# A change to a kernel

A Trainium2 kernel in raw Bass. Each change is traced through the code before it is run; then its result is given, and at the end why.

## The inputs

From the reference program:

~~~python
kernel_name = 'mk_macaron_d1_jaxref_r8_90f93d'
~~~

The reference program's inputs, by name, type and shape:

~~~text
L0_attn_input_sequence: float32 [4, 1024, 128]
L0_attn_Wk: float32 [128, 128]
L0_attn_bk: float32 [128]
L0_attn_gk: float32 [128]
L0_attn_betak: float32 [128]
L0_attn_Wq: float32 [128, 128]
L0_attn_bq: float32 [128]
L0_attn_gq: float32 [128]
L0_attn_betaq: float32 [128]
L0_attn_Wv: float32 [128, 128]
L0_attn_bv: float32 [128]
L0_attn_gv: float32 [128]
L0_attn_betav: float32 [128]
L0_ffn_wqkv: float32 [2, 128, 1536]
L0_ffn_q_scale: float32 [2, 64]
L0_ffn_k_scale: float32 [2, 64]
L0_ffn_wo: float32 [2, 512, 128]
L0_ffn_ln_g: float32 [2, 128]
L0_ffn_ln_b: float32 [2, 128]
L0_ffn_w1: float32 [2, 128, 682]
L0_ffn_b1: float32 [2, 682]
L0_ffn_w2: float32 [2, 341, 128]
L0_ffn_b2: float32 [2, 128]
~~~

## The kernel

This version passes the check below. Parts that the changes do not touch are left out, as marked.

~~~python
from contextlib import ExitStack
import numpy as np
import concourse.bass as bass
from concourse import mybir
ALU = mybir.AluOpType
ACT = mybir.ActivationFunctionType
AX = mybir.AxisListType.X
F32 = mybir.dt.float32
BF16 = mybir.dt.bfloat16
F32R = mybir.dt.float32r
P = 128
DIM = 128
HEADS = 8
DH = 64
WIN = 64
INNER = HEADS * DH
HID = DIM * 4 * 2 // 3
DEPTH = 2
SEQS = 4
SLEN = 1024
TILES = SLEN // P
ITERS = DEPTH * SEQS
NT = ITERS * TILES
PAIRS = HEADS // 2
CH = [(0, 128), (128, 128), (256, HID - 256)]
EPS = 1e-5
QK_SCALE = float(DH) ** 0.5
HALF = TILES // 2
# ... lines 29 to 31 left out
KQV, LN_OUT, LN_IN = 0, 3 * TILES, 4 * TILES
SLOTS = 5 * TILES
class Tile:
    def __init__(self, c, stack):
        self.c = c
        self.i = c % TILES
        self.first = stack * NT
    def count(self, back=0, every=1, unit=1):
        return ((self.c - back + self.first) // every + 1) * unit
    def loads(self):
        return self.c // TILES // SEQS + (self.first // NT * DEPTH + 1)
# ... lines 43 to 49 stand in the diff
            return Tile(c, stack) if 0 <= c < NT else None
        return f
    def burst_of(g):
        if (g - BURST) % TILES or g < BURST:
            return None
# ... lines 55 to 60 stand in the diff
    rope_d = nc.dram_tensor("rope_d", [DEPTH, P, TILES, 2, 2, DH], F32, kind="Internal").ap()
    qkv_d = nc.dram_tensor("qkv_d", [DEPTH, P, 2, 3 * INNER], F32, kind="Internal").ap()
    w1_d = nc.dram_tensor("w1_d", [DEPTH, P, 2, 2 * HID], F32, kind="Internal").ap()
    mid = nc.dram_tensor("mid", [SEQS, SLEN, DIM], F32, kind="Internal").ap()
    with ExitStack() as ctx:
        def sb(name, shape, dt=F32):
            return ctx.enter_context(nc.sbuf_tensor(name, shape, dt))
        def ps(name, cols):
            return ctx.enter_context(nc.psum_tensor(name, [P, cols], F32))
        def sem(name):
            return ctx.enter_context(nc.semaphore(name))
        def sems(name, n):
            return [sem(f"{name}{k}") for k in range(n)]
# ... lines 74 to 77 left out
        zeros = sb("zeros", [P, DIM])
        mhalf = sb("mhalf", [P, HEADS])
        epsilon = sb("epsilon", [P, HEADS])
# ... lines 81 to 92 left out
        w_kqv = sb("w_kqv", [P, 3, DIM])
        b_kqv = sb("b_kqv", [P, 3 * DIM])
        kq_gb = sb("kq_gb", [P, 4])
        v_gb = sb("v_gb", [P, 2, DIM])
        x_att = sb("x_att", [P, TILES, DIM])
        x_mid = sb("x_mid", [P, TILES, DIM])
        x_b2 = sb("x_b2", [P, TILES, DIM])
        x_new = sb("x_new", [P, TILES, DIM])
        h = sb("h", [P, 4, DIM])
        hT = sb("hT", [P, 2, 2, P])
        sq = sb("sq", [P, 2 * INNER])
# ... lines 104 to 107 left out
        rope_c = sb("rope_c", [P, 2 * INNER])
        rope_s = sb("rope_s", [P, 2 * INNER])
        q_r = sb("q_r", [P, 2, INNER])
        k_a = sb("k_a", [P, INNER])
        k_r = sb("k_r", [P, 2, INNER])
        qT = sb("qT", [P, 2, PAIRS, P])
        kT = sb("kT", [P, PAIRS, 4, WIN])
# ... lines 115 to 117 left out
        shift = sb("shift", [P, 2, HEADS])
        probs = sb("probs", [P, 2, HEADS, P])
        rsums = sb("rsums", [P, 2, HEADS])
        pT = sb("pT", [P, HEADS, P])
# ... lines 122 to 128 left out
        h2n = sb("h2n", [P, 2, DIM])
        h2T = sb("h2T", [P, 2, SLEN])
        gelu = sb("gelu", [P, 2, HALF * P])
# ... lines 132 to 144 stand in the diff
        QK = ps("QK", 1024)
        VB = ps("VB", 512)
        SC = ps("SC", 1024)
        TO = ps("TO", 1536)
        TT, OB = TO[:, 0:1024], TO[:, 1024:1536]
        s_w = sem("s_w")
        s_zero = sem("s_zero")
# ... lines 152 to 161 left out
        s_rope = sems("s_rope", TILES)
# ... lines 163 to 200 left out
        s_h2 = sems("s_h2", 4)
# ... lines 202 to 212 left out
        s_w2 = sem("s_w2")
        s_xn = sem("s_xn")
# ... lines 215 to 247 stand in the diff
        half_step = (x_att, x_mid, x_b2, sq)
        y_in = gelu[:].rearrange("p a (t c) -> p (a t) c", c=DIM)
        rope_raw = probs[:].rearrange("p b h k -> p (b h k)")
        staged = act2[:].rearrange("p a b c -> p (a b c)")
# ... lines 252 to 256 left out
        rope_of = [(rope[:, 0:HALF].rearrange("p t a b d -> p t (a b d)"),
                    rope[:, HALF:TILES].rearrange("p t a b d -> p t (a b d)")),
                   tuple(buf[:].rearrange("p (t m) -> p t m", m=4 * DH) for buf in (rope_c, rope_s))]
        qkv_of = [(w_qkv[:, 0, :], w_qkv[:, 1, :]),
                  (own_cols[:, third:2 * third], prev_cols[:, 2 * INNER + third:2 * INNER + 2 * third])]
# ... lines 262 to 267 stand in the diff
            for k, (a, b) in enumerate(((0, 0), (0, 1), (1, 0))):
                last = mm(dst, fr(left(a)), fr(right(b)), start=(k == 0), stop=(k == 2))
            return last
        def flat(buf):
            return buf[:].rearrange("p t c -> p (t c)") if len(buf.shape) == 3 else buf[:]
        def tokens(buf):
            return buf[:] if len(buf.shape) == 3 else buf[:].rearrange("p (t c) -> p t c", t=TILES)
        def banks(k):
            src = TT if k % 2 == 0 else QK
# ... lines 277 to 282 left out
        def rows(ap):
            return ap.rearrange("(t p) c -> p t c", p=P)
# ... lines 285 to 287 left out
        def _(sp):
# ... lines 289 to 329 left out
            def moves(tile):
# ... lines 331 to 335 left out
                if t := tile(WO):
                    i, k = t.i, t.i % 4
                    need(sp, s_xm, t.count())
                    sp.dma_start(h2[:, k, 0:64], x_mid[:, i, 0:64]).then_inc(s_h2[k], 16)
                    sp.dma_start(h2[1:128, k, 64:128], x_mid[0:127, i, 64:128]).then_inc(s_h2[k], 16)
                    before = x_mid[127:128, i - 1, 64:128] if i else zeros[0:1, 0:64]
                    sp.dma_start(h2[0:1, k, 64:128], before).then_inc(s_h2[k], 16)
            def store(l, s, n):
                for half in range(2):
                    need(sp, s_xn, n * 2 + (half + 1))
                    a, b = half * HALF, (half + 1) * HALF
                    sp.dma_start(rows(stream[l + 1, s, 1 + a * P:1 + b * P, :]), x_new[:, a:b, :]).then_inc(s_st, 16)
            def stack(k):
                first = k * ITERS
                def iteration(n, at=(), after_burst=None):
                    l, s = divmod(n, SEQS)
                    for j in range(TILES):
                        def tile(skew):
                            c = n * TILES + j - skew
# ... lines 355 to 360 stand in the diff
                                do()
                        moves(tile)
                        if j == BURST - TILES and n:
                            lb, sb_ = divmod(n - 1, SEQS)
                            store(lb, sb_, n - 1 + first)
                            if after_burst:
                                after_burst()
                def wait_tile(s_, n, unit=1):
                    need(sp, s_, (n + k * NT + 1) * unit)
                if k == 0:
                    load_wo(0)
                    for s in range(SEQS):
                        sp.wait_ge(g_y, s + 1)
                        sp.dma_start(rows(stream[0, s, 1:, :]), arrived[s][:]).then_inc(g_sto, 16)
                    sp.wait_ge(s_lo, 4)
                    store_tables(1)
                    sp.wait_ge(s_w, N_CONST)
                    sp.wait_ge(s_b1, 1)
# ... lines 379 to 385 stand in the diff
                    sp.wait_ge(s_ffnw, 96 - 15)
                    store_tables(0)
                for n in range(1, SEQS - 1):
                    iteration(n)
# ... lines 390 to 403 left out
                iteration(SEQS, [(0, rope_after(5)), (1, rope_after(6)), (2, after_qkv), (2, rope_after(7)), (6, after_wo)],
                          lambda: load_ffn(1))
                for n in range(SEQS + 1, ITERS):
                    iteration(n)
                for g in range(NT, LAST + 1):
                    moves(lambda skew: Tile(g - skew, k) if 0 <= g - skew < NT else None)
                store(1, SEQS - 1, first + ITERS - 1)
# ... lines 411 to 447 stand in the diff
            def transpose(dst, src):
                return nc.tensor.transpose(dst, src, ident[:])
            pe.wait_ge(s_w, N_CONST)
            pe.wait_ge(s_cast, 2)
            for l in range(DEPTH):
                for g in range(2):
                    for c, (at, n) in enumerate(CH):
# ... lines 455 to 459 left out
            def probs_transposed(t, half):
                pe.wait_ge(s_p, t.count(unit=2) + (half - 1))
# ... lines 462 to 485 left out
            def step(stack):
# ... lines 487 to 572 left out
            def ffn(tile, n):
                last_in = tile(FFN_IN)
                pe.wait_ge(s_ffnw, last_in.loads() * 96 - 15)
                def w1_pair(k):
                    half, c = divmod(k, 3)
                    at, m = CH[c]
# ... lines 579 to 586 left out
                    for dst, col in ((g, HID + at), (a, at)):
                        product(mm, dst[0:m], lambda x: w_1[:, x, col:col + m],
                                lambda x: h2T[:, x, half * 512:half * 512 + 512]).then_inc(s_w1, 1)
                def w2_half(half):
                    dst = VB if half == 0 else OB
                    pe.wait_ge(s_act2, n * 6 + (3 * half + 3))
# ... lines 593 to 597 left out
                    for q in range(HALF):
                        for c, (at, m) in enumerate(CH):
                            last = mm(dst[:, q * DIM:q * DIM + DIM], act2[0:m, half, c, q * P:q * P + P],
# ... lines 601 to 603 left out
                    w1_pair(k)
                w2_half(0)
# ... lines 606 to 659 stand in the diff
            v = nc.vector
            v.memset(zeros[:], 0.0).then_inc(s_zero, 1)
            v.memset(v_prev[:, 0, :], 0.0).then_inc(s_zero, 1)
# ... lines 663 to 677 stand in the diff
                    last = v.tensor_scalar(dst[:, k, :], src[:, k, :], mv_g[:, m, 0:1], rs_g[:, m:m + 1],
                                           ALU.subtract, ALU.mult)
                return last
            dve.wait_ge(s_zero, ZEROED)
            for s in range(SEQS):
                dve.wait_ge(g_in[s], 16)
# ... lines 684 to 691 stand in the diff
            dve.wait_ge(s_w, N_CONST)
            v.tensor_copy(ident_b[:], ident[:]).then_inc(s_cast, 1)
            v.tensor_copy(mask_b[:], mask_f[:]).then_inc(s_cast, 1)
            def rotation(l, i, n):
                at = i % HALF
                return v.tensor_tensor(rope_of[l][i // HALF][:, at:at + n], rope_raw.rearrange("p (t m) -> p t m", t=TILES)[:, i:i + n],
                                       gains[:, l].rearrange("p a b d -> p (a b d)").unsqueeze(1).to_broadcast([P, n, 4 * DH]),
                                       ALU.mult)
            for l in (1, 0):
                if l:
                    for i in (0, HALF):
                        rotation(l, i, HALF).then_inc(s_lo, 1)
# ... lines 704 to 720 left out
            def highest(t, half):
                dve.wait_ge(s_s, t.count())
                v.tensor_reduce(top[:, t.i % 2, 4 * half:4 * half + 4],
                                SC[:, half * 512:half * 512 + 512].rearrange("q (h k) -> q h k", h=4),
                                AX, ALU.max).then_inc(s_mx, 1)
            def shifted(t, half):
                hd = slice(4 * half, 4 * half + 4)
                dve.wait_ge(s_mx, t.count(unit=2) + (half - 1))
                v.scalar_tensor_tensor(out=shift[:, t.i % 2, hd], in0=top[:, t.i % 2, hd], scalar=-1.0,
                                       in1=qgain[:, t.i % 2, :].rearrange("p (c e) -> p e c", e=2)[:, half], op0=ALU.mult, op1=ALU.mult).then_inc(s_sh, 1)
            def clipped(t):
# ... lines 732 to 734 left out
                need(dve, s_qg, t.count(back=2))
                v.tensor_scalar(clip2[:, b, 0:8], norm2[:, b, 0:8], 1e-24, QK_SCALE ** -2,
                                ALU.max, ALU.mult).then_inc(s_cl, 1)
            def step(tile, burst, before):
                if before is not None:
# ... lines 740 to 745 stand in the diff
                        v.tensor_tensor(x_new[:, half * HALF:half * HALF + HALF, :], src,
                                        x_b2[:, half * HALF:half * HALF + HALF, :], ALU.add).then_inc(s_xn, 1)
# ... lines 748 to 753 left out
                if t := tile(WO):
# ... lines 755 to 758 left out
                    v.tensor_tensor(x_mid[:, i, :], OB[:, 0:DIM], x_att[:, i, :], ALU.add).then_inc(s_xm, 1)
# ... lines 760 to 762 left out
                if t := tile(QKV):
# ... lines 764 to 767 left out
                    for m, signal in ((0, s_q), (1, s_k)):
                        dve.wait_ge(signal, t.count())
                        src = qk(QK[:, :])[:, m]
# ... lines 771 to 806 left out
                if t := tile(TH):
# ... lines 808 to 812 left out
                    v.tensor_tensor(fr(hT[:, b, 1, :]), VB[:, 0:P], hT[:, b, 0, :], ALU.subtract).then_inc(s_hl, 1)
                if t := tile(FFN_IN):
                    dve.wait_ge(s_h2T, t.count())
                    own = slice(t.i * P, t.i * P + P)
                    v.tensor_tensor(fr(h2T[:, 1, own]), VB[:, P:2 * P], h2T[:, 0, own], ALU.subtract).then_inc(s_h2l, 1)
                if burst is not None:
                    n = burst
                    for k in range(6):
                        half, c = divmod(k, 3)
# ... lines 822 to 824 left out
                        v.scalar_tensor_tensor(out=act2[0:m, half, c, :], in0=banks(k)[0][0:m], scalar=b_1[0:m, c:c + 1],
                                               in1=gelu[0:m, k % 2, :], op0=ALU.add, op1=ALU.mult).then_inc(s_act2, 1)
            dve.wait_ge(s_tab, 6 * 16)
            dve.wait_ge(s_qkvw, 1)
# ... lines 829 to 899 stand in the diff
                v.scalar_tensor_tensor(out=flat(kept[s]), in0=flat(half_step[s]), scalar=0.5, in1=flat(kept[s]),
                                       op0=ALU.mult, op1=ALU.add).then_inc(g_x2, 1)
        @block.scalar
        def _(act):
            def copy(dst, src):
                return nc.scalar.activation(dst, src, ACT.Copy)
            def exponentials(t, half):
                b = t.i % 2
                act.wait_ge(s_sh, t.count(unit=2) + (half - 1))
                for hd in range(4 * half, 4 * half + 4):
                    last = nc.scalar.activation(probs[:, b, hd, :], SC[:, hd * P:hd * P + P], ACT.Exp,
                                                bias=shift[:, b, hd:hd + 1], scale=qgain[:, b, hd % 4 * 2 + half:hd % 4 * 2 + half + 1])
                last.then_inc(s_p, 1)
            def step(tile, burst, before):
# ... lines 914 to 952 left out
                if t := tile(ATT):
                    act.wait_ge(s_to, t.count())
                    need(act, s_y, t.count(back=1))
                    copy(oT[:], OB[:].rearrange("d (c t) -> d c t", c=PAIRS)).then_inc(s_oT, 1)
                if burst is not None:
                    n = burst
                    for k in range(6):
# ... lines 960 to 964 left out
                        nc.scalar.activation(gelu[0:m, k % 2, :], banks(k)[1][0:m], ACT.Gelu,
                                             bias=b_1[0:m, 3 + c:4 + c]).then_inc(s_gelu, 1)
            act.wait_ge(s_w, N_CONST)
            for l in (1, 0):
                copy(fr(qkv_of[l][0]), qkv_raw[l]).then_inc(s_hi, 1)
                act.wait_ge(s_fold, 1)
                copy(fr(w1_of[l][0]), w_1ln[:, l, :]).then_inc(s_hi, 1)
            act.wait_ge(s_tab, 6 * 16)
            act.wait_ge(s_zero, ZEROED)
# ... lines 974 to 1004 stand in the diff
            pool.wait_ge(s_zero, ZEROED)
            def rstd(slot, lot):
                own = slice(slot, slot + TILES)
                pool.wait_ge(g_mv, lot)
                g.tensor_tensor(ve_g[:, own], mv_g[:, own, 1], epsilon[:, 0:TILES], ALU.add).then_inc(g_ve, 1)
                pool.wait_ge(g_ve, lot)
                g.tensor_tensor(rs_g[:, own], ve_g[:, own], mhalf[:, 0:TILES], ALU.pow).then_inc(g_rs, 1)
# ... lines 1012 to 1017 left out
            def step(tile, burst, before):
                if t := tile(FFN_IN):
                    i, b = t.i, t.i % 2
                    need(pool, s_mv2, t.count())
                    g.tensor_tensor(ve2[:, b, :], mv2[:, b, 1:2], epsilon[:, 0:1], ALU.add).then_inc(s_ve2, 1)
# ... lines 1023 to 1030 left out
                if t := tile(QKV + 1):
                    b = t.i % 2
                    pool.wait_ge(s_cl, t.count(unit=2) - 1)
                    g.tensor_tensor(rnorm[:, b, :], clip2[:, b, 8:16], mhalf[:, 0:8], ALU.pow).then_inc(s_rn, 1)
# ... lines 1035 to 1037 left out
                    g.tensor_tensor(k_r[:, b, :].rearrange("p (h d) -> p h d", h=HEADS),
                                    k_a[:].rearrange("p (h d) -> p h d", h=HEADS),
                                    rnorm[:, b, :].unsqueeze(2).to_broadcast([P, HEADS, DH]), ALU.mult).then_inc(s_kr, 1)
                    pool.wait_ge(s_cl, t.count(unit=2))
                    need(pool, s_p, t.count(back=2, unit=2))
                    g.tensor_tensor(qgain[:, b, :], clip2[:, b, 0:8], mhalf[:, 0:8], ALU.pow).then_inc(s_qg, 1)
                if t := tile(QKV):
                    b = t.i % 2
                    pool.wait_ge(s_rot, t.count())
                    need(pool, s_tqk, t.count(back=2, unit=2))
                    g.tensor_tensor(q_r[:, b, :], rope_c[:, 0:512], rope_s[:, 0:512], ALU.add).then_inc(s_qr, 1)
                    need(pool, s_kr, t.count(back=1))
# ... lines 1050 to 1071 stand in the diff
    half_idx = np.arange(0, DH, 2, dtype=f)
    inv_freq = (f(1.0) / np.power(f(10000.0), half_idx / f(DH))).astype(f)
# ... lines 1074 to 1077 left out
    scale = np.power(base[None, :], power[:, None]).astype(f)
# ... lines 1079 to 1087 left out
    own, prev = (c <= r), (c >= r)
# ... lines 1089 to 1094 left out
    return (np.ascontiguousarray(rope), np.ascontiguousarray(mask), np.eye(P, dtype=f))
# ... lines 1096 to 1124 left out
~~~

## The check

Each version is built for the chip and then run in the instruction-level simulator with its race detector on. The run must end, and the outputs must be finite and agree with the reference within bounds. A version can fail by a data race, a semaphore race, a deadlock, NaN or inf, wrong values, a read of memory that it has not written, or a refusal by the build. The simulator fills memory that was never written with NaN and refuses most reads of bytes that still belong to an earlier tile. The race detector takes semaphore waits and drains, with what follows from them, as order. Queue order serves between TensorE's matmuls and transposes, except in the row-tile case below; on another engine it does not order a compute instruction's write after an earlier compute instruction's read, whatever the distance. It also counts as data races, when nothing orders them, two engines on one PSUM bank and 32-partition quadrant, reads included; two matmuls from different row tiles of one tiling mode into one bank and quadrant; and two Pool instructions in which different Q7 cores both read or both write the same 16 partitions, the cores being counted from each operand's start partition. A wait on an engine's compute instruction covers its earlier compute instructions. Most reads of SBUF or PSUM bytes last written under another tensor's name are refused, padding included.

## Change 1, to the kernel above

~~~diff
--- before.py
+++ after.py
@@ -43,7 +43,7 @@
 def need(eng, sem, count):
     if count > 0:
         eng.wait_ge(sem, count)
-def pipeline(step, stack):
+def pipeline(step, stack, after_two=None):
     def tile_of(g):
         def f(skew):
             c = g - skew
@@ -55,6 +55,15 @@
         return (g - BURST) // TILES + stack * ITERS
     for g in range(LAST + 2):
         step(tile_of(g), burst_of(g), burst_of(g - 1))
+        if g == 1 and after_two:
+            after_two()
+AHEAD = TILES + 1
+ROWS = SEQS * TILES
+def row(g):
+    return (g, *divmod(g, TILES)) if 0 <= g < ROWS else None
+def prepared(g, j):
+    s, r = divmod(g + AHEAD - j, TILES)
+    return s if r == 0 and 0 <= s < SEQS else None
 def build(nc, x_in, w_attn, b_attn, kq_gain, v_gain, wqkv, qk_gain, wo_in, ln_gb, w1_in, b1_in, w2_in,
           b2_in, rope_in, mask_in, ident_in, out):
     stream = nc.dram_tensor("stream", [DEPTH + 1, SEQS, SLEN + 1, DIM], F32, kind="Internal").ap()
@@ -132,13 +141,16 @@
         act2 = sb("act2", [P, 2, 3, HALF * P])
         v_g = sb("v_g", [P, TILES, DIM])
         x_2 = sb("x_2", [P, TILES, DIM])
+        x_2b = sb("x_2b", [P, TILES, DIM])
         pT2 = sb("pT2", [P, TILES, P])
         st_g = sb("st_g", [P, SLOTS, 6])
         mv_g = sb("mv_g", [P, SLOTS, 2])
         ve_g = sb("ve_g", [P, SLOTS])
         rs_g = sb("rs_g", [P, SLOTS])
+        mn_g = sb("mn_g", [P, SLOTS])
+        nb_g = sb("nb_g", [P, SLOTS])
+        minus = sb("minus", [P, TILES])
         fence = sb("fence", [P, 1])
-        mx_g = sb("mx_g", [P, 2])
         nm_g = sb("nm_g", [P, 2])
         sm_g = sb("sm_g", [P, 2])
         rl_g = sb("rl_g", [P, 2])
@@ -215,33 +227,48 @@
         s_st = sem("s_st")
         g_in = sems("g_in", SEQS)
         g_fin = sems("g_fin", SEQS)
-        g_ld = sem("g_ld")
-        g_x1 = sem("g_x1")
         g_st = sem("g_st")
         g_mv = sem("g_mv")
         g_ve = sem("g_ve")
         g_rs = sem("g_rs")
         g_y = sem("g_y")
+        g_sto = sem("g_sto")
+        g_ld = sem("g_ld")
+        g_x1 = sem("g_x1")
+        g_sti = sem("g_sti")
+        g_mvi = sem("g_mvi")
+        g_rsi = sem("g_rsi")
+        g_nbi = sem("g_nbi")
+        g_yn = sem("g_yn")
         g_xy = sem("g_xy")
         g_ty = sem("g_ty")
         g_yT = sem("g_yT")
         g_pr = sem("g_pr")
         g_z = sem("g_z")
+        g_stk = sem("g_stk")
+        g_mvk = sem("g_mvk")
+        g_rsk = sem("g_rsk")
+        g_nbk = sem("g_nbk")
         g_zn = sem("g_zn")
-        g_vg = sem("g_vg")
         g_tk = sem("g_tk")
         g_kT = sem("g_kT")
+        g_vg = sem("g_vg")
         g_s = sem("g_s")
-        g_mx = sem("g_mx")
         g_nm = sem("g_nm")
         g_p = sem("g_p")
         g_tp = sem("g_tp")
-        g_pTv = sem("g_pTv")
-        g_pTa = sem("g_pTa")
+        g_pT = sem("g_pT")
         g_o = sem("g_o")
         g_rl = sem("g_rl")
         g_x2 = sem("g_x2")
-        g_sto = sem("g_sto")
+        g_sto2 = sem("g_sto2")
+        g_mvo = sem("g_mvo")
+        g_rso = sem("g_rso")
+        g_nbo = sem("g_nbo")
+        g_on = sem("g_on")
+        g_mid = sems("g_mid", SEQS)
+        g_new = sems("g_new", SEQS)
+        g_out = sem("g_out")
         block = ctx.enter_context(nc.Block())
         arrived = (x_att, x_mid, x_b2, x_2)
         kept = (v_g, x_2, pT2, pT)
@@ -262,6 +289,11 @@
         w1_of = [(w_1[:, 0, :], w_1[:, 1, :]),
                  tuple(buf[:].rearrange("p b n -> p (b n)")[:, 0:2 * HID] for buf in (q_r, k_r))]
         y_T = q_r[:].rearrange("p b n -> p (b n)")
+        z = act2[:].rearrange("p a b c -> p (a b c)").rearrange("p (i m) -> p i m", i=TILES)
+        k_T = (rope_c[:], kT[:].rearrange("d c s k -> d (c s k)"))
+        q_T = (rope_s[:], sq[:])
+        v_n = (v_g[:], qT[:].rearrange("p b c t -> p (b c t)").rearrange("p (t c) -> p t c", c=DIM))
+        x_o = (x_2, x_2b)
         def fr(ap):
             return ap.bitcast(F32R)
         def product(mm, dst, left, right):
@@ -355,6 +387,8 @@
                             return Tile(c, k) if 0 <= c < NT else None
                         if j == 0 and l > 0:
                             need(sp, s_st, (first - 1 + n) * 32 + 16)
+                        if j == 0 and l == 0 and k == 1:
+                            sp.wait_ge(g_new[s], 16)
                         loads(tile(0), l, s)
                         for when, do in at:
                             if when == j:
@@ -379,7 +413,13 @@
                     load_ffn(0, whole=False)
                     sp.wait_ge(g_sto, 16 * SEQS)
                     sp.wait_ge(s_st, 16)
-                iteration(0)
+                def last_of_attention():
+                    attention_stores(SEQS - 1)
+                    sp.wait_ge(g_o, ROWS)
+                    for s in range(SEQS - 1):
+                        sp.wait_ge(g_mid[s], 16)
+                        sp.dma_start(tokens(kept[s]), rows(mid[s])).then_inc(g_fin[s], 16)
+                iteration(0, [(2, last_of_attention)] if k else ())
                 if k == 0:
                     sp.wait_ge(s_rope[TILES - 1], 1)
                     sp.wait_ge(s_qkvw, 1)
@@ -411,37 +451,34 @@
             stack(0)
             stack_done(sp, 0)
             def attention_loads(s):
+                need(sp, g_x1, s)
                 sp.dma_start(x_att[:], rows(x_in[s])).then_inc(g_ld, 16)
                 sp.dma_start(x_b2[:], rows(stream[DEPTH, s, 1:, :])).then_inc(g_ld, 16)
-            def attention(s, more):
-                if more:
-                    sp.wait_ge(g_x1, s + 1)
-                    attention_loads(s + 1)
+            def attention_stores(s):
                 sp.wait_ge(g_x2, (s + 1) * TILES)
-                sp.dma_start(rows(mid[s]), x_2[:]).then_inc(g_sto, 16)
-                sp.wait_ge(g_y, s * 2 + (SEQS + 2))
-                sp.dma_start(rows(stream[0, s, 1:, :]), x_new[:]).then_inc(g_sto, 16)
+                sp.dma_start(rows(mid[s]), x_o[s % 2][:]).then_inc(g_mid[s], 16)
+                sp.wait_ge(g_on, s + 1)
+                sp.dma_start(rows(stream[0, s, 1:, :]), x_new[:]).then_inc(g_new[s], 16)
             attention_loads(0)
             load_qkv(0)
             load_wo(0)
             for i in range(TILES):
                 load_rope(0, i)
             load_ffn(0)
-            with sp.Fori(0, SEQS - 1) as s:
-                attention(s, True)
-            attention(SEQS - 1, False)
-            sp.wait_ge(g_sto, SEQS * 3 * 16)
+            for s in range(1, SEQS):
+                attention_loads(s)
             for s in range(SEQS - 1):
-                sp.dma_start(tokens(kept[s]), rows(mid[s])).then_inc(g_fin[s], 16)
+                attention_stores(s)
+            sp.wait_ge(g_x1, SEQS)
             stack(1)
             stack_done(sp, 1)
             sp.dma_start(tokens(kept[SEQS - 1]), rows(mid[SEQS - 1])).then_inc(g_fin[SEQS - 1], 16)
             for s in range(SEQS):
                 sp.dma_start(tokens(half_step[s]), rows(stream[DEPTH, s, 1:, :])).then_inc(g_fin[s], 16)
             for s in range(SEQS):
-                sp.wait_ge(g_x2, SEQS * TILES + s + 1)
-                sp.dma_start(rows(out[s]), tokens(kept[s])).then_inc(g_sto, 16)
-            sp.wait_ge(g_sto, SEQS * 4 * 16)
+                sp.wait_ge(g_x2, ROWS + s + 1)
+                sp.dma_start(rows(out[s]), tokens(kept[s])).then_inc(g_out, 16)
+            sp.wait_ge(g_out, SEQS * 16)
         @block.tensor
         def _(pe):
             mm = nc.tensor.matmul
@@ -606,54 +643,90 @@
                 w2_half(1)
             pipeline(step(0), 0)
             stack_done(pe, 0)
-            with pe.Fori(0, SEQS) as s:
-                pe.wait_ge(g_y, s * 2 + (SEQS + 1))
-                for i in range(TILES):
-                    last = transpose(TT[:, i * P:i * P + P], y_in[:, i, :])
+            def projected(s, i):
+                if i == 0:
+                    pe.wait_ge(g_yT, s * 2 + 2)
+                else:
+                    pe.wait_ge(g_z, s * TILES + i)
+                mm(VB[:, 0:384], y_T[:, i * P:i * P + P],
+                   w_kqv[:, :, :].rearrange("p a b -> p (a b)"), start=True, stop=True).then_inc(g_pr, 1)
+            def y_turned(s, half):
+                if half == 0:
+                    pe.wait_ge(g_yn, s + 1)
+                    need(pe, g_kT, s * 4)
+                else:
+                    pe.wait_ge(g_yT, s * 2 + 1)
+                for i in range(HALF):
+                    last = transpose(VB[:, i * P:i * P + P], y_in[:, half * HALF + i, :])
                 last.then_inc(g_ty, 1)
-                pe.wait_ge(g_yT, s + 1)
-                for i in range(TILES):
-                    if i >= 2:
-                        pe.wait_ge(g_z, s * TILES + (i - 1))
-                    mm(QK[:, i % 2 * 512:i % 2 * 512 + 384], y_T[:, i * P:i * P + P],
-                       w_kqv[:, :, :].rearrange("p a b -> p (a b)"), start=True, stop=True).then_inc(g_pr, 1)
-                zn = act2[:].rearrange("p a b c -> p (a b c)").rearrange("p (i m) -> p i m", i=TILES)
-                for m, dst in ((0, TT), (1, SC)):
+            def z_turned(s, m, half):
+                n = 2 * m + half
+                if half == 0:
                     pe.wait_ge(g_zn, s * 3 + (m + 1))
-                    for i in range(TILES):
-                        last = transpose(dst[:, i * P:i * P + P], zn[:, i, m * DIM:m * DIM + DIM])
-                    last.then_inc(g_tk, 1)
-                pe.wait_ge(g_kT, s * 2 + 2)
-                for i in range(TILES + 2):
-                    if i < TILES:
-                        dst = QK if i % 2 else SC
-                        if i >= 2:
-                            pe.wait_ge(g_p, s * TILES + (i - 1))
-                        for m in range(2):
-                            last = mm(dst[:, m * 512:m * 512 + 512], rope_c[:, i * P:i * P + P],
-                                      rope_s[:, m * 512:m * 512 + 512], start=True, stop=True)
-                        last.then_inc(g_s, 1)
-                    if 0 <= (k := i - 1) < TILES:
-                        pe.wait_ge(g_p, s * TILES + (k + 1))
-                        if k:
-                            pe.wait_ge(g_pTv, s * TILES + k)
-                            pe.wait_ge(g_pTa, s * TILES + k)
-                        for m in range(TILES):
-                            last = transpose(TT[:, m * P:m * P + P], probs[:, k % 2, m, :])
-                        last.then_inc(g_tp, 1)
-                    if 0 <= (k := i - 2):
-                        pe.wait_ge(g_pTv, s * TILES + (k + 1))
-                        pe.wait_ge(g_pTa, s * TILES + (k + 1))
-                        if k >= 2:
-                            pe.wait_ge(g_x2, s * TILES + (k - 1))
-                        if k == 0:
-                            pe.wait_ge(g_vg, s * 2 + 2)
-                        dst = OB if k % 2 else VB
-                        src = pT2 if k % 2 else pT
-                        for m in range(TILES):
-                            last = mm(dst[:, 0:DIM], src[:, m, :], v_g[:, m, :], start=(m == 0), stop=(m == TILES - 1))
-                        last.then_inc(g_o, 1)
-                pe.wait_ge(g_x2, s * TILES + TILES)
+                if n:
+                    pe.wait_ge(g_kT, s * 4 + n)
+                else:
+                    pe.wait_ge(g_z, s * TILES + TILES)
+                for i in range(HALF):
+                    last = transpose(VB[:, i * P:i * P + P], z[:, half * HALF + i, m * DIM:m * DIM + DIM])
+                last.then_inc(g_tk, 1)
+            for g in range(-AHEAD, ROWS + 2):
+                if t := row(g):
+                    g, s, i = t
+                    dst = QK if g % 2 else SC
+                    if i == 0:
+                        pe.wait_ge(g_kT, s * 4 + 4)
+                    need(pe, g_p, g - 1)
+                    for m in range(2):
+                        last = mm(dst[:, m * 512:m * 512 + 512], k_T[s % 2][:, i * P:i * P + P],
+                                  q_T[s % 2][:, m * 512:m * 512 + 512], start=True, stop=True)
+                    last.then_inc(g_s, 1)
+                if (s := prepared(g, 2)) is not None:
+                    y_turned(s, 1)
+                if (s := prepared(g, 3)) is not None:
+                    projected(s, 1)
+                if (s := prepared(g, 4)) is not None:
+                    projected(s, 4)
+                if (s := prepared(g, 5)) is not None:
+                    projected(s, 7)
+                if (s := prepared(g, 7)) is not None:
+                    z_turned(s, 0, 1)
+                if (s := prepared(g, 8)) is not None:
+                    z_turned(s, 1, 1)
+                if t := row(g - 1):
+                    k, s, i = t
+                    pe.wait_ge(g_p, k + 1)
+                    need(pe, g_pT, k)
+                    for m in range(TILES):
+                        last = transpose(TT[:, m * P:m * P + P], probs[:, k % 2, m, :])
+                    last.then_inc(g_tp, 1)
+                if (s := prepared(g, 3)) is not None:
+                    projected(s, 2)
+                if (s := prepared(g, 4)) is not None:
+                    projected(s, 5)
+                if t := row(g - 2):
+                    k, s, i = t
+                    pe.wait_ge(g_pT, k + 1)
+                    need(pe, g_x2, k)
+                    if i == 0:
+                        pe.wait_ge(g_vg, s * 2 + 2)
+                    src = pT2 if k % 2 else pT
+                    for m in range(TILES):
+                        last = mm(OB[:, 0:DIM], src[:, m, :], v_n[s % 2][:, m, :], start=(m == 0), stop=(m == TILES - 1))
+                    last.then_inc(g_o, 1)
+                if (s := prepared(g, 1)) is not None:
+                    y_turned(s, 0)
+                if (s := prepared(g, 2)) is not None:
+                    projected(s, 0)
+                if (s := prepared(g, 3)) is not None:
+                    projected(s, 3)
+                if (s := prepared(g, 4)) is not None:
+                    projected(s, 6)
+                if (s := prepared(g, 6)) is not None:
+                    z_turned(s, 0, 0)
+                if (s := prepared(g, 7)) is not None:
+                    z_turned(s, 1, 0)
+            pe.wait_ge(g_x2, ROWS)
             pipeline(step(1), 1)
         @block.vector
         def _(dve):
@@ -663,15 +736,16 @@
             v.memset(b_1all[:], 0.0).then_inc(s_zero, 1)
             v.memset(mhalf[:], -0.5).then_inc(s_zero, 1)
             v.memset(epsilon[:], EPS).then_inc(s_zero, 1)
+            v.memset(minus[:], -1.0).then_inc(s_zero, 1)
             def stats(tile, slot):
                 return v.bn_stats(st_g[:, slot, :], tile)
-            def stats_fence(n):
-                dve.wait_ge(g_st, n * 2 - 1)
-                v.tensor_copy(fence[:], zeros[:, 0:1]).then_inc(g_st, 1)
-            def aggregate(n, slot):
-                for k in range(slot, slot + n):
+            def stats_fence(signal, n):
+                dve.wait_ge(signal, n * 2 - 1)
+                v.tensor_copy(fence[:], zeros[:, 0:1]).then_inc(signal, 1)
+            def aggregate(slot):
+                for k in range(slot, slot + TILES):
                     last = v.bn_aggr(mv_g[:, k, :], st_g[:, k, :])
-                last.then_inc(g_mv, 1)
+                return last
             def normalise(dst, src, slot):
                 for k in range(TILES):
                     m = slot + k
@@ -684,8 +758,8 @@
                 for k in range(TILES):
                     last = stats(arrived[s][:, k, :], s * TILES + k)
                 last.then_inc(g_st, 1)
-                stats_fence(s + 1)
-                aggregate(TILES, s * TILES)
+                stats_fence(g_st, s + 1)
+                aggregate(s * TILES).then_inc(g_mv, 1)
             for s in range(SEQS):
                 dve.wait_ge(g_rs, s + 1)
                 normalise(arrived[s], arrived[s], s * TILES).then_inc(g_y, 1)
@@ -740,6 +814,8 @@
                     for half in range(2):
                         dve.wait_ge(s_w2, before * 2 + (half + 1))
                         if half == 0:
+                            if before == ITERS:
+                                dve.wait_ge(g_new[SEQS - 1], 16)
                             dve.wait_ge(s_xb2, tile(FFN_IN + 1).count())
                             dve.wait_ge(s_st, before * 32 + 16)
                         src = (VB if half == 0 else OB)[:, :].rearrange("p (t c) -> p t c", t=HALF)
@@ -829,71 +905,85 @@
             v.memset(v_own[:, :, :].rearrange("p t (h d) -> p (t h) d", d=DH + 1)[:, :, DH:DH + 1], 1.0).then_inc(s_vone, 1)
             pipeline(step, 0)
             stack_done(dve, 0)
-            with dve.Fori(0, SEQS) as s:
-                lot, rs = s * 3 + SEQS, s * 5 + SEQS
-                dve.wait_ge(g_ld, s * 32 + 32)
-                v.scalar_tensor_tensor(out=flat(x_mid), in0=flat(x_b2), scalar=0.5, in1=flat(x_att),
-                                       op0=ALU.mult, op1=ALU.add).then_inc(g_x1, 1)
-                dve.wait_ge(g_x1, s + 1)
-                for k in range(TILES):
-                    last = stats(x_mid[:, k, :], LN_IN + k)
-                last.then_inc(g_st, 1)
-                stats_fence(lot + 1)
-                aggregate(TILES, LN_IN)
-                dve.wait_ge(g_rs, rs + 1)
-                normalise(y_in, x_mid, LN_IN).then_inc(g_y, 1)
-                z = act2[:].rearrange("p a b c -> p (a b c)").rearrange("p (i m) -> p i m", i=TILES)
-                for i in range(TILES + 1):
-                    if i < TILES:
-                        dve.wait_ge(g_pr, s * TILES + (i + 1))
-                        v.tensor_tensor(z[:, i, :], QK[:, i % 2 * 512:i % 2 * 512 + 384], b_kqv[:], ALU.add).then_inc(g_z, 1)
-                    if i:
-                        dve.wait_ge(g_z, s * TILES + i)
-                        for m in range(3):
-                            last = stats(z[:, i - 1, m * DIM:m * DIM + DIM], KQV + m * TILES + i - 1)
-                last.then_inc(g_st, 1)
-                stats_fence(lot + 2)
+            def shifted_in(s, i):
+                dve.wait_ge(g_pr, s * TILES + (i + 1))
+                if i == 0:
+                    need(dve, g_tk, s * 4)
+                    need(dve, g_vg, s * 2 - 1)
+                v.tensor_tensor(z[:, i, :], VB[:, 0:384], b_kqv[:], ALU.add).then_inc(g_z, 1)
+            def z_stats(s, i):
+                dve.wait_ge(g_z, s * TILES + (i + 1))
                 for m in range(3):
-                    aggregate(TILES, KQV + m * TILES)
-                for m in range(3):
-                    dve.wait_ge(g_rs, rs + (m + 2))
-                    zz = z[:, :, m * DIM:m * DIM + DIM]
-                    normalise(zz, zz, KQV + m * TILES).then_inc(g_zn, 1)
-                dve.wait_ge(g_sto, (s * 2 + SEQS) * 16)
-                for i in range(TILES + 2):
-                    if i < TILES:
-                        b = i % 2
-                        dve.wait_ge(g_s, s * TILES + (i + 1))
-                        v.tensor_reduce(mx_g[:, b:b + 1], (QK if b else SC)[:, :], AX, ALU.max).then_inc(g_mx, 1)
-                        dve.wait_ge(g_mx, s * TILES + (i + 1))
-                        v.tensor_scalar(nm_g[:, b:b + 1], mx_g[:, b:b + 1], -1.0, None, ALU.mult).then_inc(g_nm, 1)
-                    if 0 <= (k := i - 1) < TILES:
-                        b = k % 2
-                        dve.wait_ge(g_tp, s * TILES + (k + 1))
-                        if k >= 2:
-                            dve.wait_ge(g_o, s * TILES + (k - 1))
-                        v.tensor_copy((pT2 if b else pT)[:, 0:4, :],
-                                      TT[:, 0:512].rearrange("k (h q) -> k h q", h=4)).then_inc(g_pTv, 1)
-                        if k >= 2:
-                            dve.wait_ge(g_x2, s * TILES + (k - 1))
-                        v.reciprocal(rl_g[:, b:b + 1], sm_g[:, b:b + 1]).then_inc(g_rl, 1)
-                    if 0 <= (k := i - 2):
-                        b = k % 2
-                        dve.wait_ge(g_rl, s * TILES + (k + 1))
-                        dve.wait_ge(g_o, s * TILES + (k + 1))
-                        if k == 0:
-                            dve.wait_ge(g_xy, s + 1)
-                        v.scalar_tensor_tensor(out=x_2[:, k, :], in0=(OB if b else VB)[:, 0:DIM], scalar=rl_g[:, b:b + 1],
-                                               in1=sq[:, k * DIM:k * DIM + DIM], op0=ALU.mult, op1=ALU.add).then_inc(g_x2, 1)
-                        if k:
-                            dve.wait_ge(g_x2, s * TILES + k)
-                            stats(x_2[:, k - 1, :], LN_OUT + k - 1)
-                dve.wait_ge(g_x2, s * TILES + TILES)
-                stats(x_2[:, TILES - 1, :], LN_OUT + TILES - 1).then_inc(g_st, 1)
-                stats_fence(lot + 3)
-                aggregate(TILES, LN_OUT)
-                dve.wait_ge(g_rs, rs + 5)
-                normalise(x_new, x_2, LN_OUT).then_inc(g_y, 1)
+                    last = stats(z[:, i, m * DIM:m * DIM + DIM], KQV + m * TILES + i)
+                if i == TILES - 1:
+                    last.then_inc(g_stk, 1)
+            for g in range(-AHEAD, ROWS + 3):
+                if (s := prepared(g, 2)) is not None:
+                    pass
+                if (s := prepared(g, 3)) is not None:
+                    shifted_in(s, 0)
+                    shifted_in(s, 1)
+                    z_stats(s, 0)
+                if (s := prepared(g, 4)) is not None:
+                    shifted_in(s, 3)
+                    shifted_in(s, 4)
+                    z_stats(s, 3)
+                if (s := prepared(g, 5)) is not None:
+                    shifted_in(s, 6)
+                    shifted_in(s, 7)
+                    z_stats(s, 6)
+                    z_stats(s, 7)
+                    stats_fence(g_stk, s + 1)
+                    for m in range(3):
+                        need(dve, g_nbk, s * 3)
+                        aggregate(KQV + m * TILES).then_inc(g_mvk, 1)
+                if t := row(g):
+                    g, s, i = t
+                    b = g % 2
+                    dve.wait_ge(g_s, g + 1)
+                    v.tensor_reduce(nm_g[:, b:b + 1], (QK if b else SC)[:, :], AX, ALU.max, negate=True).then_inc(g_nm, 1)
+                if (s := prepared(g, 3)) is not None:
+                    shifted_in(s, 2)
+                    z_stats(s, 1)
+                    z_stats(s, 2)
+                if (s := prepared(g, 4)) is not None:
+                    shifted_in(s, 5)
+                    z_stats(s, 4)
+                    z_stats(s, 5)
+                if t := row(g - 1):
+                    k, s, i = t
+                    b = k % 2
+                    dve.wait_ge(g_p, k + 1)
+                    need(dve, g_x2, k - 1)
+                    v.reciprocal(rl_g[:, b:b + 1], sm_g[:, b:b + 1]).then_inc(g_rl, 1)
+                if (s := prepared(g, 0)) is not None:
+                    dve.wait_ge(g_ld, s * 32 + 32)
+                    need(dve, g_xy, s)
+                    v.scalar_tensor_tensor(out=flat(x_mid), in0=flat(x_b2), scalar=0.5, in1=flat(x_att),
+                                           op0=ALU.mult, op1=ALU.add).then_inc(g_x1, 1)
+                    dve.wait_ge(g_x1, s + 1)
+                    for k in range(TILES):
+                        last = stats(x_mid[:, k, :], LN_IN + k)
+                    last.then_inc(g_sti, 1)
+                    stats_fence(g_sti, s + 1)
+                    need(dve, g_nbi, s)
+                    aggregate(LN_IN).then_inc(g_mvi, 1)
+                if t := row(g - 2):
+                    k, s, i = t
+                    b = k % 2
+                    dve.wait_ge(g_rl, k + 1)
+                    dve.wait_ge(g_o, k + 1)
+                    if i == 0:
+                        dve.wait_ge(g_xy, s + 1)
+                    v.scalar_tensor_tensor(out=x_o[s % 2][:, i, :], in0=OB[:, 0:DIM], scalar=rl_g[:, b:b + 1],
+                                           in1=x_o[s % 2][:, i, :], op0=ALU.mult, op1=ALU.add).then_inc(g_x2, 1)
+                    dve.wait_ge(g_x2, k + 1)
+                    last = stats(x_o[s % 2][:, i, :], LN_OUT + i)
+                    if i == TILES - 1:
+                        last.then_inc(g_sto2, 1)
+                        stats_fence(g_sto2, s + 1)
+                        need(dve, g_nbo, s)
+                        aggregate(LN_OUT).then_inc(g_mvo, 1)
             pipeline(step, 1)
             for s in range(SEQS):
                 dve.wait_ge(g_fin[s], 32)
@@ -974,31 +1064,68 @@
             act.wait_ge(s_vone, 1)
             pipeline(step, 0)
             stack_done(act, 0)
-            with act.Fori(0, SEQS) as s:
-                act.wait_ge(g_ty, s + 1)
-                copy(y_T, TT[:]).then_inc(g_yT, 1)
-                for m, src, dst in ((0, TT, rope_c), (1, SC, rope_s)):
-                    act.wait_ge(g_tk, s * 2 + (m + 1))
-                    nc.scalar.activation(dst[:], src[:], ACT.Identity, bias=kq_gb[:, 2 * m + 1:2 * m + 2],
-                                         scale=kq_gb[:, 2 * m:2 * m + 1]).then_inc(g_kT, 1)
-                for i in range(TILES + 1):
-                    if i < TILES:
-                        b = i % 2
-                        act.wait_ge(g_nm, s * TILES + (i + 1))
-                        if i >= 2:
-                            act.wait_ge(g_tp, s * TILES + (i - 1))
-                            act.wait_ge(g_rl, s * TILES + (i - 1))
-                        nc.scalar.activation(probs[:, b].rearrange("p a b -> p (a b)"), (QK if b else SC)[:], ACT.Exp,
-                                             bias=nm_g[:, b:b + 1], accum_out=sm_g[:, b:b + 1]).then_inc(g_p, 1)
-                    if i:
-                        k = i - 1
-                        b = k % 2
-                        act.wait_ge(g_tp, s * TILES + (k + 1))
-                        if k >= 2:
-                            act.wait_ge(g_o, s * TILES + (k - 1))
-                        copy((pT2 if b else pT)[:, 4:8, :],
-                             TT[:, 512:1024].rearrange("k (h q) -> k h q", h=4)).then_inc(g_pTa, 1)
-            pipeline(step, 1)
+            def normalise(dst, src, slot):
+                for k in range(TILES):
+                    n = slot + k
+                    last = nc.scalar.activation(dst[:, k, :], src[:, k, :], ACT.Identity,
+                                                bias=nb_g[:, n:n + 1], scale=rs_g[:, n:n + 1])
+                return last
+            def y_moved(s, half):
+                act.wait_ge(g_ty, s * 2 + (half + 1))
+                if half == 0:
+                    need(act, g_pr, s * TILES)
+                copy(y_T[:, half * 512:half * 512 + 512], VB[:]).then_inc(g_yT, 1)
+            def z_moved(s, m, half):
+                act.wait_ge(g_tk, s * 4 + (2 * m + half + 1))
+                nc.scalar.activation((q_T if m else k_T)[s % 2][:, half * 512:half * 512 + 512], VB[:], ACT.Identity,
+                                     bias=kq_gb[:, 2 * m + 1:2 * m + 2], scale=kq_gb[:, 2 * m:2 * m + 1]).then_inc(g_kT, 1)
+            def z_normalised(s, m):
+                act.wait_ge(g_nbk, s * 3 + (m + 1))
+                zz = z[:, :, m * DIM:m * DIM + DIM]
+                normalise(zz, zz, KQV + m * TILES).then_inc(g_zn, 1)
+            def out_normalised(s):
+                act.wait_ge(g_nbo, s + 1)
+                if s:
+                    act.wait_ge(g_new[s - 1], 16)
+                normalise(x_new, x_o[s % 2], LN_OUT).then_inc(g_on, 1)
+            for g in range(-AHEAD, ROWS + 1):
+                if (s := prepared(g, 2)) is not None:
+                    y_moved(s, 0)
+                    y_moved(s, 1)
+                if (s := prepared(g, 6)) is not None:
+                    z_normalised(s, 0)
+                if (s := prepared(g, 7)) is not None:
+                    z_moved(s, 0, 0)
+                if (s := prepared(g, 8)) is not None:
+                    z_moved(s, 1, 0)
+                    z_moved(s, 1, 1)
+                if t := row(g):
+                    g, s, i = t
+                    b = g % 2
+                    act.wait_ge(g_nm, g + 1)
+                    need(act, g_tp, g - 1)
+                    need(act, g_rl, g - 1)
+                    nc.scalar.activation(probs[:, b].rearrange("p a b -> p (a b)"), (QK if b else SC)[:], ACT.Exp,
+                                         bias=nm_g[:, b:b + 1], accum_out=sm_g[:, b:b + 1]).then_inc(g_p, 1)
+                if (s := prepared(g, 7)) is not None:
+                    z_moved(s, 0, 1)
+                if t := row(g - 1):
+                    k, s, i = t
+                    act.wait_ge(g_tp, k + 1)
+                    need(act, g_o, k - 1)
+                    copy((pT2 if k % 2 else pT)[:], TT[:].rearrange("k (h q) -> k h q", h=TILES)).then_inc(g_pT, 1)
+                if (s := prepared(g, 1)) is not None:
+                    act.wait_ge(g_nbi, s + 1)
+                    need(act, g_ty, s * 2)
+                    need(act, g_xy, s)
+                    normalise(y_in, x_mid, LN_IN).then_inc(g_yn, 1)
+                if (s := prepared(g, 6)) is not None:
+                    z_normalised(s, 1)
+                if (s := prepared(g, 8)) is not None:
+                    z_normalised(s, 2)
+                if (t := row(g - 5)) and t[2] == TILES - 1:
+                    out_normalised(t[1])
+            pipeline(step, 1, lambda: out_normalised(SEQS - 1))
         @block.gpsimd
         def _(pool):
             g = nc.gpsimd
@@ -1050,22 +1177,44 @@
                     g.tensor_tensor(k_a[:], rope_c[:, 512:1024], rope_s[:, 512:1024], ALU.add).then_inc(s_ka, 1)
             pipeline(step, 0)
             stack_done(pool, 0)
-            with pool.Fori(0, SEQS) as s:
-                rstd(LN_IN, s * 5 + (SEQS + 1))
-                pool.wait_ge(g_y, s * 2 + (SEQS + 1))
-                g.tensor_tensor(sq[:], flat(x_mid), gelu[:].rearrange("p a b -> p (a b)"), ALU.add).then_inc(g_xy, 1)
-                for m in range(3):
-                    rstd(KQV + m * TILES, s * 5 + (SEQS + 2 + m))
-                pool.wait_ge(g_zn, s * 3 + 3)
-                z = act2[:].rearrange("p a b c -> p (a b c)").rearrange("p (i m) -> p i m", i=TILES)
-                vz = z[:, :, 2 * DIM:3 * DIM]
-                scaled = k_r[:].rearrange("p a (t c) -> p (a t) c", c=DIM)
-                g.tensor_tensor(scaled, vz, v_gb[:, 0:1, :].to_broadcast([P, TILES, DIM]), ALU.mult).then_inc(g_vg, 1)
-                pool.wait_ge(g_vg, s * 2 + 1)
-                g.tensor_tensor(v_g[:], scaled, v_gb[:, 1:2, :].to_broadcast([P, TILES, DIM]), ALU.add).then_inc(g_vg, 1)
-                rstd(LN_OUT, s * 5 + (SEQS + 5))
+            def rstd_and_shift(slot, n, moments, inverse, shift):
+                own = slice(slot, slot + TILES)
+                pool.wait_ge(moments, n)
+                g_ = nc.gpsimd
+                g_.tensor_tensor(ve_g[:, own], mv_g[:, own, 1], epsilon[:, 0:TILES], ALU.add)
+                g_.tensor_tensor(mn_g[:, own], mv_g[:, own, 0], minus[:], ALU.mult).then_inc(inverse, 1)
+                pool.wait_ge(inverse, 2 * n - 1)
+                g_.tensor_tensor(rs_g[:, own], ve_g[:, own], mhalf[:, 0:TILES], ALU.pow).then_inc(inverse, 1)
+                pool.wait_ge(inverse, 2 * n)
+                g_.tensor_tensor(nb_g[:, own], mn_g[:, own], rs_g[:, own], ALU.mult).then_inc(shift, 1)
+            for at in range(-AHEAD, ROWS + 3):
+                if (s := prepared(at, 0)) is not None:
+                    need(pool, g_yn, s)
+                    rstd_and_shift(LN_IN, s + 1, g_mvi, g_rsi, g_nbi)
+                if (s := prepared(at, 2)) is not None:
+                    pool.wait_ge(g_yn, s + 1)
+                    if s >= 2:
+                        pool.wait_ge(g_on, s - 1)
+                        pool.wait_ge(g_mid[s - 2], 16)
+                    g.tensor_tensor(flat(x_o[s % 2]), flat(x_mid), gelu[:].rearrange("p a b -> p (a b)"), ALU.add).then_inc(g_xy, 1)
+                if (t := row(at - 3)) and t[2] == TILES - 1:
+                    need(pool, g_on, t[1])
+                    rstd_and_shift(LN_OUT, t[1] + 1, g_mvo, g_rso, g_nbo)
+                if (s := prepared(at, 5)) is not None:
+                    need(pool, g_zn, s * 3)
+                    for m in range(3):
+                        rstd_and_shift(KQV + m * TILES, s * 3 + m + 1, g_mvk, g_rsk, g_nbk)
+                if (s := prepared(at, 8)) is not None:
+                    pool.wait_ge(g_zn, s * 3 + 3)
+                    if s >= 2:
+                        pool.wait_ge(g_o, (s - 1) * TILES)
+                    vz = z[:, :, 2 * DIM:3 * DIM]
+                    scaled = k_r[:].rearrange("p a (t c) -> p (a t) c", c=DIM)
+                    g.tensor_tensor(scaled, vz, v_gb[:, 0:1, :].to_broadcast([P, TILES, DIM]), ALU.mult).then_inc(g_vg, 1)
+                    pool.wait_ge(g_vg, s * 2 + 1)
+                    g.tensor_tensor(v_n[s % 2], scaled, v_gb[:, 1:2, :].to_broadcast([P, TILES, DIM]), ALU.add).then_inc(g_vg, 1)
             pipeline(step, 1)
-ZEROED = 5
+ZEROED = 6
 N_CONST = 16 * 16
 def tables():
     f = np.float32
~~~

### Trace

1. The diff in order.
- `pipeline` gains `after_two`; new `AHEAD` = 9, `ROWS` = 32, `row`, `prepared`.
- SBUF: adds `x_2b` (4 KiB per partition), `mn_g`, `nb_g`, `minus`; drops `mx_g`.
- Semaphores: one set per LayerNorm (`g_sti/g_mvi/g_rsi/g_nbi`, the k and o sets, `g_yn`, `g_on`), and `g_mid`, `g_new` per sequence.
- Views `z`, `k_T`, `q_T`, `v_n`, `x_o`, each double-buffered on s % 2 except `z`.
- SP: loads and stores unrolled; `last_of_attention` inside stack 1; `g_new[s]` waits.
- PE: a skewed loop g = -9..33; VB carries y transposes, projections and z transposes; OB carries the output; SC and QK the scores; TT the probability transposes.
- DVE: the same skew, negated max, statistics; `minus` memset; `ZEROED` 6.
- ACT: normalisations and all evacuation of VB and TT.
- Pool: `rstd_and_shift`, the residual sum into `x_o`, v gains; loop at = -9..34.

2. The schedule in numbers. `prepared(g, j)` is s when g + 9 - j = 8s, so stage j of sequence s stands at g = 8s - 9 + j. For s=0 stage 0 is g=-9 and stage 8 is g=-1; row 0 is g=0. For s=1 stage 2 is g=1; for s=2 stage 2 is g=9; for s=3 it is g=17. `row(7)` is (7, 0, 7), the last row of sequence 0.

3. VB as one shared bank. Does each writer wait for the previous reader? `y_turned(s,0)` needs `g_kT` 4s, the last `z_moved` of s-1. `y_turned(s,1)` waits `g_yT` 2s+1; `projected(s,0)` waits 2s+2; `projected(s,i)` waits `g_z` 8s+i, which is DVE's read of the previous product. `z_turned(s,0,0)` waits `g_z` 8s+8, and the later ones `g_kT` 4s+n. For s=0 these are 0, 1, 2, then 1..7, 8, and 1, 2, 3. Every bank handover has a wait.

4. Scores and probabilities. The score of row g lands in SC or QK after `need(pe, g_p, g - 1)`, so the Exp of row g-2 has finished. `nm_g` at row g is rewritten after `g_s` g+1, which follows that same Exp. ACT's rewrite of `probs` and `sm_g` needs `g_tp` and `g_rl` at g-1. TT is rewritten after `g_pT` k, and OB after `g_x2` k. At g=2 those are 1, 1, 1: row 0 in each case. These close.

5. `rstd_and_shift`: the first add has no increment. Is `ve_g` ordered before the pow? The next Pool instruction increments `inverse` to 2n-1, Pool waits for that, and the wait covers the earlier add. For the k set, n = 3s+m+1, with two increments a call, so n=1 waits 1 and 2, and n=3 waits 5 and 6. All operands start at partition 0 and lie in SBUF, so each core keeps its own partitions. Legal and ordered.

6. New names before their first read: `minus` is set on DVE and Pool waits `s_zero` at `ZEROED` = 6; the memsets were five and are now six. `x_o[0]` and `x_o[1]` are written whole by Pool (`g_xy`) before DVE reads them after `g_xy` s+1. `nb_g` is written before `g_nbi`, `g_nbk`, `g_nbo`, on which ACT waits.

7. Statistics reuse. `st_g` at LN_IN is rewritten after `need(dve, g_xy, s)`; that increment lies behind `g_yn`, `g_nbi` and `g_mvi`, so the earlier aggregate has finished. At LN_OUT the next `stats` waits `g_x2` k+1, a DVE instruction issued after the aggregate, and that wait covers it.

8. Pool's reuse of `x_o`. At stage 2 the code is `if s >= 2: pool.wait_ge(g_on, s - 1)` then `pool.wait_ge(g_mid[s - 2], 16)`, before the sum that overwrites `x_o[s % 2]`. For s=0 (at=-7) and s=1 (at=1) the block is skipped. For s=2 it stands at at=9 and waits `g_on` >= 1. Who raises `g_on` to 1, and what does that need?

9. Only `out_normalised(s)` increments `g_on`. Its first call on ACT is at `row(g - 5)` with index 7, so g=12, and it begins with `act.wait_ge(g_nbo, 1)`. `g_nbo` is raised only by `rstd_and_shift(LN_OUT, t[1] + 1, g_mvo, g_rso, g_nbo)` on Pool, under `(t := row(at - 3)) and t[2] == TILES - 1`. For sequence 0, at - 3 = 7 gives at=10. In Pool's own stream at=9 stands before at=10.

10. So Pool at at=9 waits for `g_on` >= 1; `g_on` needs ACT; ACT needs `g_nbo` >= 1; `g_nbo` needs the Pool instruction of at=10, behind the blocked wait. Could another increment satisfy it? `g_on` starts at zero and has no other incrementer; the pass through `after_two` in `pipeline(step, 1, ...)` comes after ACT's whole loop. Could Pool run at=10 early? The wait stands on Pool's own stream, and the Trainium skill describes the GpSimd queue as strict FIFO, so the later instructions do not pass it. The cycle is closed.

11. Is that point reached? Work for s=0 and s=1 asks only for earlier things: Pool at at=7 issues s=1's v gains, stage 8, after `g_zn` 6, which ACT raises at g=5..7. At at=8 Pool has only LN_IN for s=2 (stage 0 is g=7) behind it and nothing else to do. SP's `attention_loads(2)` needs `g_x1` 2, raised at DVE's g=-1 stage 0 of s=1. Nothing stops Pool before at=9. The other engines then run dry: DVE at g=15 needs `g_xy` 3 for stage 0 of s=3, PE at g=16 needs more of s=2, and SP in `attention_stores(0)` waits `g_on` 1.

12. Remaining places, briefly. SP's `attention_stores(0)` issues its `g_mid[0]` store once `g_x2` is 8, so that second Pool wait would close; it is only `g_on` that cannot. The growth in SBUF is about 4 KiB and the total cannot be formed, as many allocations are left out. `negate=True` on the max reduction gives the same value that the removed multiply by -1 gave.

13. Forecast. The accesses traced before at=9 are ordered by waits. The circular wait of Pool on `g_on` through ACT and `g_nbo` is certain on every schedule, at the third sequence. No earlier fault is printed, so the run is expected to stop there with Pool, then the rest, waiting for ever.

Verdict before the run: it deadlocks (chance of passing: 3 in 100).

### Result

The version deadlocked.

~~~text
DeadlockException: Deadlock detected!
simulate(): machine quiescent with 18 timeline(s) still parked — deadlock:
  core 0 I-19717: parked on SemWait { wait: SyncWait { sync_type: semaphore, id: 222, ant_name: Some("g_s"), wait_mode: sem_ge_imm, wait_value: Some(15), wait_reg: None }, receive_overhead_ns: 7 }
  core 0 I-26059: parked on SemWait { wait: SyncWait { sync_type: semaphore, id: 233, ant_name: Some("g_nbo"), wait_mode: sem_ge_imm, wait_value: Some(1), wait_reg: None }, receive_overhead_ns: 8 }
[cut]
~~~

## Trying a fix

Steps 8 to 10 found this fault. The parked wait for `g_nbo` 1 is ACT's `out_normalised(0)`; PE's wait for `g_s` 15 is not the origin. A repair must place Pool's `x_o` sum after at=10; stage 6 puts it at 13, before DVE's g=15 needs `g_xy` 3.

~~~diff
--- before.py
+++ after.py
@@ -417,4 +417,5 @@
                     attention_stores(SEQS - 1)
                     sp.wait_ge(g_o, ROWS)
+                    sp.wait_ge(g_mid[SEQS - 2], 16)
                     for s in range(SEQS - 1):
                         sp.wait_ge(g_mid[s], 16)
@@ -473,4 +474,5 @@
             stack(1)
             stack_done(sp, 1)
+            sp.wait_ge(g_mid[SEQS - 1], 16)
             sp.dma_start(tokens(kept[SEQS - 1]), rows(mid[SEQS - 1])).then_inc(g_fin[SEQS - 1], 16)
             for s in range(SEQS):
@@ -1192,5 +1194,5 @@
                     need(pool, g_yn, s)
                     rstd_and_shift(LN_IN, s + 1, g_mvi, g_rsi, g_nbi)
-                if (s := prepared(at, 2)) is not None:
+                if (s := prepared(at, 6)) is not None:
                     pool.wait_ge(g_yn, s + 1)
                     if s >= 2:
~~~

The sums move to at = -3, 5, 13 and 21, behind `LN_OUT` at 10 and 18 and ahead of every `g_xy` need. Two hidden orders are supplied: the load of `x_2` from `mid[1]` waits for the store that reads `x_2` into `mid[2]`, and the load from `mid[3]` waits for its store. Both stores are issued earlier, so neither wait closes a cycle. A race in stack 1 or the space total remains the risk. Chance of passing: 72 in 100.

The patched version passed the check.

The run confirms the moved sum, though not on a chip; it cures the deadlock and drops no wait. "PE's wait for `g_s` 15" is false: DVE's `dve.wait_ge(g_s, g + 1)` waits. "must place" after at=10 is too strong: LN_OUT at `row(at - 2)`, set above the old block, also precedes it. The two `g_mid` waits, "hidden orders" in the forecast, are not proven; later `g_new` increments likely imply them.

## Why change 1 failed

The rule is a cycle of waits over in-order streams: an engine may not wait for an increment that depends on its own later instruction. Before the change, Pool's `pool.Fori` body ended each sequence with `rstd(LN_OUT, ...)` ahead of the next sequence's sum. That sum's wait on `g_y`, for `s * 2 + (SEQS + 1)`, did count the earlier sequence's output normalisation, but the Pool instructions that the normalisation needed were already issued, so no cycle closed. A chip would hang as well, since the Trainium skill names an unsatisfiable set of semaphore waits as a cause of hangs (not run on a chip).

The trace in hindsight. The forecast was right, by the real cause. Steps 8 to 10 decided it, and they hold.

Step 11 is false on the aftermath. "DVE at g=15 needs `g_xy` 3": the message shows `g_s` >= 15, so DVE stops at g=14. "PE at g=16 needs more of s=2": PE stops at g=13, after its 14th score, where `z_turned(2, 0, 0)` waits for `g_zn` 7, since ACT is blocked at g=12. Neither touches the cycle.

Step 1 is false where it gives ACT "all evacuation of VB and TT": `shifted_in` on DVE reads the projections out of `VB[:, 0:384]`, as step 3 itself uses. Step 4's "1, 1, 1" at g=2 does not cover OB, where k is 0 and `need(pe, g_x2, k)` emits no wait. Neither bears on the verdict. The patched version settles step 12's open SBUF total, as it keeps the same buffers. The Pool order that decides is printed, and no deciding step used left-out lines.

To carry over. When a loop is skewed by stages over several engines and a buffer-reuse wait is added, compute the trip of that wait and the trip, on the same engine, of every instruction its increment depends on. A producer that stands after the wait in the waiting engine's own stream, at a later trip or further down the same trip, closes a cycle.
